# A change to a kernel

A Trainium2 kernel in Tile for eight cores. Each change is traced through the code before it is run; then its result is given, and at the end why.

## The inputs

From the reference program:

~~~python
kernel_name = 'mk_seq_postln_d1_jaxref_r8_73e5c8'
~~~

The reference program's inputs, by name, type and shape, before any split over the cores:

~~~text
L0_attn_x: bfloat16 [2, 1024, 256]
L0_attn_w_dkv: bfloat16 [256, 64]
L0_attn_w_kr: bfloat16 [256, 64]
L0_attn_w_uk: bfloat16 [64, 2048]
L0_attn_w_uv: bfloat16 [64, 2048]
L0_attn_w_dq: bfloat16 [256, 192]
L0_attn_w_qr: bfloat16 [192, 1024]
L0_attn_w_uq: bfloat16 [192, 2048]
L0_attn_w_o: bfloat16 [2048, 256]
L0_ffn_w1: bfloat16 [682, 256]
L0_ffn_w3: bfloat16 [682, 256]
L0_ffn_w2: bfloat16 [256, 682]
~~~

## The kernel

This version passes the check below. Lines that stand in the diff are not repeated here, as marked.

~~~python
import numpy as np
import ml_dtypes
from contextlib import ExitStack
import concourse.bass as bass
import concourse.tile as tile
from concourse import mybir
BF = mybir.dt.bfloat16
HF = mybir.dt.float16
F32 = mybir.dt.float32
ACT = mybir.ActivationFunctionType
ALU = mybir.AluOpType
AX = mybir.AxisListType
S = 1024
D = 256
TOK = 256
HID = 682
HS = 86
# ... lines 18 to 23 stand in the diff
        "L0_attn_x": ("core_a", None, None),
        "L0_attn_w_uq": (None, ALL8),
        "L0_attn_w_uk": (None, ALL8),
        "L0_attn_w_uv": (None, ALL8),
        "L0_attn_w_o": (ALL8, None),
        "L0_ffn_w2": (ALL8, None),
    }
def _tables():
    inv = 1.0 / 10000.0 ** (np.arange(0, 64, 2, dtype=np.float32) / 64.0)
    ang = np.arange(S, dtype=np.float32)[:, None] * inv[None, :].astype(np.float32)
    cc = np.repeat(np.cos(ang).T, 2, axis=0)
    ss = np.repeat(np.sin(ang).T, 2, axis=0)
    ss[0::2] *= -1.0
    full = np.stack([np.concatenate([cc, cc]), np.concatenate([ss, ss])], axis=1)
    keys = np.concatenate([full[0:64, :, 0:512], full[64:128, :, 512:1024]], axis=0)
    return np.ascontiguousarray(full).astype(np.float16), np.ascontiguousarray(keys).astype(np.float16)
def kernel(tc: tile.TileContext, ins: dict, outs: list) -> None:
    nc = tc.nc
    x = ins["L0_attn_x"]
    g = lambda n: ins["L0_attn_" + n]
    f = lambda n: ins["L0_ffn_" + n]
    out = outs[0]
    groups = [list(range(8))]
    full_np, keys_np = _tables()
    table = nc.inline_tensor(full_np, name="rope_tab")
    ktable = nc.inline_tensor(keys_np, name="rope_keys")
    eye_h = nc.inline_tensor(np.eye(128, dtype=np.float16), name="eye_h")
    eye_b = nc.inline_tensor(np.eye(128, dtype=ml_dtypes.bfloat16), name="eye_b")
    mk = np.ones((8, 128), np.float32)
    mk[7, 0:6] = 0.0
    mask_t = nc.inline_tensor(mk, name="mask_t")
# ... lines 55 to 63 stand in the diff
        eyeh = cp.tile([128, 128], HF, name="eyeh")
# ... lines 65 to 103 stand in the diff
        for i, n in enumerate(("w1", "w3")):
            nc.sync.dma_start(out=w13[:, i, :], in_=f(n)[bass.ds(hoff, HS), :])
# ... lines 106 to 136 stand in the diff
        def swap(dst, src, eng):
            d = dst.rearrange("p (i two) -> p i two", two=2)
            v = src.rearrange("p (i two) -> p i two", two=2)
            for b in range(2):
                eng.tensor_copy(d[:, :, b], v[:, :, 1 - b])
        wks = cp.tile([128, 2, 64], BF, name="wks")
# ... lines 143 to 236 stand in the diff
        part_all = cp.tile([128, 8, 3], F32, name="part_all")
# ... lines 238 to 297 stand in the diff
            st = wp.tile([128, 6], F32, name="st")
# ... lines 299 to 377 stand in the diff
~~~

## The check

Each version is built for the chip and then run in the instruction-level simulator with its race detector on. The run must end, and the outputs must be finite and agree with the reference within bounds. A version can fail by a data race, a semaphore race, a deadlock, NaN or inf, wrong values, a read of memory that it has not written, or a refusal by the build. The simulator fills memory that was never written with NaN and refuses most reads of bytes that still belong to an earlier tile. Tile gives a tile its slot at its first write; tiles of one tag take their slots in the order in which the code first writes them, while other ready work may be reordered; a deadlock over slots is found when the kernel is built.

## Change 1, to the kernel above

~~~diff
--- before.py
+++ after.py
@@ -18,6 +18,9 @@
 SHIFT = 60.0
 SCALE = float(1.0 / np.sqrt(np.float32(192.0)))
 EPS = 1e-5
+L_LO = float(np.exp(-60.0))
+L_HI = float(np.exp(80.0))
+BIAS = -SHIFT
 ALL8 = ("core_a", "core_b", "hbm")
 def input_shard_spec():
     return {
@@ -55,9 +58,8 @@
     with ExitStack() as es:
         cp = es.enter_context(tc.sbuf_pool(name="const", bufs=1))
         wp = es.enter_context(tc.sbuf_pool(name="work", bufs=2))
-        ppool = es.enter_context(tc.sbuf_pool(name="pt", bufs=4))
+        ppool = es.enter_context(tc.sbuf_pool(name="pt", bufs=5))
         psS = es.enter_context(tc.psum_pool(name="psS", bufs=2))
-        psA = es.enter_context(tc.psum_pool(name="psA", bufs=1))
         psB = es.enter_context(tc.psum_pool(name="psB", bufs=1))
         xb = [cp.tile([128, 4, 256], BF, name=f"xb{i}") for i in range(2)]
         eyeb = cp.tile([128, 128], BF, name="eyeb")
@@ -65,39 +67,34 @@
         wuqs = cp.tile([128, 2, 256], BF, name="wuqs")
         wuks = cp.tile([64, 256], BF, name="wuks")
         wk = cp.tile([128, 2, 192], BF, name="wk")
-        wdq = cp.tile([128, 2, 256], BF, name="wdq")
+        wdq = cp.tile([128, 2, 192], BF, name="wdq")
         kt = cp.tile([128, 2, 512], HF, name="kt")
         qt = cp.tile([128, 2, TOK], HF, name="qt")
         wqr = cp.tile([128, 1024], BF, name="wqr")
-        wqr2 = cp.tile([128, 1024], BF, name="wqr2")
-        wqr2r = cp.tile([128, 1024], BF, name="wqr2r")
+        wqr2 = cp.tile([64, 1024], BF, name="wqr2")
         wqrs = cp.tile([128, 1024], BF, name="wqrs")
+        wqr2s = cp.tile([64, 1024], BF, name="wqr2s")
         wuvs = cp.tile([64, 256], BF, name="wuvs")
         wos = cp.tile([128, 2, 256], BF, name="wos")
         w13 = cp.tile([HS, 2, 256], BF, name="w13")
         w2s = cp.tile([32, 688], BF, name="w2s")
         xo = cp.tile([128, 2, 256], BF, name="xo")
         mask = cp.tile([128, 1], F32, name="mask")
-        nc.sync.dma_start(out=xb[0][:], in_=x[0, 0:512].rearrange("(t p) d -> p t d", p=128))
-        nc.sync.dma_start(out=xb[1][:], in_=x[0, 512:1024].rearrange("(t p) d -> p t d", p=128))
-        nc.scalar.dma_start(out=eyeb[:], in_=eye_b[:, :])
-        nc.scalar.dma_start(out=wuqs[:, 0, :], in_=g("w_uq")[0:128, :])
-        nc.scalar.dma_start(out=wuqs[0:64, 1, :], in_=g("w_uq")[128:192, :])
-        nc.scalar.dma_start(out=wuqs[64:128, 1, :], in_=g("w_uq")[128:192, :])
-        nc.scalar.dma_start(out=wuks[:], in_=g("w_uk")[:, :])
+        nc.sync.dma_start(out=eyeb[:], in_=eye_b[:, :])
+        nc.scalar.dma_start(out=xb[0][:], in_=x[0, 0:512].rearrange("(t p) d -> p t d", p=128))
+        nc.sync.dma_start(out=wuqs[:, 0, :], in_=g("w_uq")[0:128, :])
+        nc.sync.dma_start(out=wuqs[0:64, 1, :], in_=g("w_uq")[128:192, :])
+        nc.sync.dma_start(out=wuks[:], in_=g("w_uk")[:, :])
+        nc.scalar.dma_start(out=xb[1][:], in_=x[0, 512:1024].rearrange("(t p) d -> p t d", p=128))
+        nc.scalar.dma_start(out=wdq[:], in_=g("w_dq").rearrange("(c p) n -> p c n", p=128))
+        nc.scalar.dma_start(out=wqr[:], in_=g("w_qr")[0:128, :])
         nc.sync.dma_start(out=wk[:, :, 0:64], in_=g("w_kr").rearrange("(c p) n -> p c n", p=128))
         nc.sync.dma_start(out=wk[:, :, 64:128], in_=g("w_dkv").rearrange("(c p) n -> p c n", p=128))
-        nc.scalar.dma_start(out=wdq[:, :, 0:192], in_=g("w_dq").rearrange("(c p) n -> p c n", p=128))
-        nc.sync.dma_start(out=wqr[:], in_=g("w_qr")[0:128, :])
         nc.sync.dma_start(out=kt[:], in_=ktable[:, :, :])
-        nc.sync.dma_start(out=wqr2[0:64, :], in_=g("w_qr")[128:192, :])
-        nc.sync.dma_start(out=wqr2r[64:128, :], in_=g("w_qr")[128:192, :])
         pid = nc.sync.partition_id()
         off = (pid % 4) * TOK
+        nc.sync.dma_start(out=wqr2[:], in_=g("w_qr")[128:192, :])
         nc.sync.dma_start(out=qt[:], in_=table[:, :, bass.ds(off, TOK)])
-        nc.sync.dma_start(out=eyeh[:], in_=eye_h[:, :])
-        nc.sync.dma_start(out=wuvs[:], in_=g("w_uv")[:, :])
-        nc.sync.dma_start(out=wos[:], in_=g("w_o").rearrange("(h p) n -> p h n", p=128))
         hoff = nc.s_assert_within(pid * HS - (pid // 7) * 6, 0, HID - HS,
                                   skip_runtime_bounds_check_because="pid <= 7, and pid // 7 takes the last slice back to HID - HS")
         nc.gpsimd.memset(w2s[:, 602:608], 0.0)
@@ -106,31 +103,50 @@
         nc.sync.dma_start(out=w2s[:, 0:602], in_=f("w2")[:, 0:602])
         nc.sync.dma_start(out=w2s[:, 608:688], in_=f("w2")[:, 602:682])
         nc.sync.dma_start(out=mask[:], in_=mask_t[bass.ds(pid, 1), :].rearrange("a p -> p a"))
+        nc.sync.dma_start(out=wuvs[:], in_=g("w_uv")[:, :])
+        nc.sync.dma_start(out=wos[:], in_=g("w_o").rearrange("(h p) n -> p h n", p=128))
+        nc.sync.dma_start(out=eyeh[:], in_=eye_h[:, :])
         nc.sync.dma_start(out=xo[:], in_=x[0, bass.ds(off, TOK), :].rearrange("(t p) d -> p t d", p=128))
         mhalf = cp.tile([128, 1], F32, name="mhalf")
         nc.gpsimd.memset(mhalf[:], -0.5)
         ones = cp.tile([128, 128], F32, name="ones")
         nc.gpsimd.memset(ones[:], 1.0)
-        nshift = cp.tile([128, 1], F32, name="nshift")
-        nc.gpsimd.memset(nshift[:], -SHIFT)
+        warm = cp.tile([128, 1], F32, name="warm")
+        nc.scalar.activation(warm[:], mhalf[:], ACT.Exp)
         pid_pe = nc.tensor.partition_id()
         off_pe = (pid_pe % 4) * TOK
+        es.enter_context(tc.manual_schedule(engines={mybir.EngineType.PE}))
+        def s_tile(dt=F32):
+            return psS.tile([128, 2, 512], dt, name="ps_s")
+        def bank(tag, shape, dt=F32):
+            return psB.tile(shape, dt, name="ps_" + tag)
         wqk_all = cp.tile([128, 8, 256], HF, name="wqk_all")
         wvo_all = cp.tile([128, 8, 256], HF, name="wvo_all")
         wqk_own = cp.tile([128, 256], HF, name="wqk_own")
-        tT = cp.tile([128, 640], BF, name="tT")
-        p = psA.tile([128, 640], BF, name="ps_a")
+        tT = cp.tile([128, 512], BF, name="tT")
+        xT = cp.tile([128, 2, S], BF, name="xT")
+        def x_t(n):
+            p = s_tile(BF)
+            for c in range(2):
+                for t in range(4):
+                    nc.tensor.transpose(p[:, c, t * 128:(t + 1) * 128], xb[n][:, t, c * 128:(c + 1) * 128], eyeb[:])
+            nc.vector.tensor_copy(xT[:, 0, n * 512:(n + 1) * 512], p[:, 0, :])
+            nc.scalar.copy(xT[:, 1, n * 512:(n + 1) * 512], p[:, 1, :])
+        p = bank("L", [128, 512], BF)
         for h in range(2):
-            for r in range(2):
-                nc.tensor.transpose(p[:, (h * 2 + r) * 128:(h * 2 + r + 1) * 128], wuqs[:, r, h * 128:(h + 1) * 128], eyeb[:])
-            nc.tensor.transpose(p[:, 512 + h * 64:576 + h * 64], wuks[:, h * 128:(h + 1) * 128], eyeb[0:64, 0:64])
+            nc.tensor.transpose(p[:, h * 192:h * 192 + 128], wuqs[:, 0, h * 128:(h + 1) * 128], eyeb[:])
+            nc.tensor.transpose(p[:, h * 192 + 128:h * 192 + 192], wuqs[0:64, 1, h * 128:(h + 1) * 128], eyeb[0:64, 0:64])
+            nc.tensor.transpose(p[:, 384 + h * 64:448 + h * 64], wuks[:, h * 128:(h + 1) * 128], eyeb[0:64, 0:64])
         nc.vector.tensor_copy(tT[:], p[:])
-        p = psB.tile([128, 2, 128], F32, name="ps_l")
-        for r in range(2):
-            for h in range(2):
-                nc.tensor.matmul(p[:, r, (1 - h) * 64:(2 - h) * 64], tT[:, (h * 2 + r) * 128:(h * 2 + r + 1) * 128],
-                                 tT[:, 512 + h * 64:576 + h * 64], start=True, stop=True)
-        nc.vector.tensor_copy(wqk_own[:], p[:].rearrange("p r n -> p (r n)"))
+        x_t(0)
+        p = bank("L", [128, 2, 128])
+        for h in range(2):
+            nc.tensor.matmul(p[:, 0, (1 - h) * 64:(2 - h) * 64], tT[:, h * 192:h * 192 + 128], tT[:, 384 + h * 64:448 + h * 64], start=True, stop=True)
+        for h in range(2):
+            nc.tensor.matmul(p[0:64, 1, (1 - h) * 64:(2 - h) * 64], tT[:, h * 192 + 128:h * 192 + 192], tT[:, 384 + h * 64:448 + h * 64], start=True, stop=True)
+        nc.gpsimd.memset(wqk_own[64:128, 128:256], 0.0)
+        nc.vector.tensor_copy(wqk_own[:, 0:128], p[:, 0, :])
+        nc.vector.tensor_copy(wqk_own[0:64, 128:256], p[0:64, 1, :])
         with tc.collective(replica_groups=groups, shared_outs=[wqk_all[:]], sems=1) as cc:
             inc = cc.remote_dma_broadcast_einops(wqk_all[:], wqk_own[:], remote_sem=cc.sems[0], repeat="R p f -> S p R f")
             cc.wait_inc(cc.sems[0], inc, acquire=[wqk_all[:]])
@@ -143,94 +159,114 @@
         for c in range(2):
             swap(wks[:, c, :], wk[:, c, 0:64], nc.gpsimd)
         nc.gpsimd.tensor_copy(wk[:, :, 128:192], wk[:, :, 64:128])
-        nc.gpsimd.tensor_copy(wdq[:, :, 192:256], wdq[:, :, 128:192])
         for hf in range(2):
             sl = slice(hf * 512, hf * 512 + 512)
             swap(wqrs[:, sl], wqr[:, sl], nc.gpsimd)
-            swap(wqr2[64:128, sl], wqr2r[64:128, sl], nc.gpsimd)
-        xT = cp.tile([128, 2, S], BF, name="xT")
-        for n in range(2):
-            p = psS.tile([128, 2, 512], BF, name="ps_s")
+            swap(wqr2s[:, sl], wqr2[:, sl], nc.gpsimd)
+        x_t(1)
+        cq = cp.tile([128, 2, TOK], HF, name="cq")
+        pc = bank("A", [128, 2, 256])
+        for m, mm in ((0, 128), (1, 64)):
             for c in range(2):
-                for t in range(4):
-                    nc.tensor.transpose(p[:, c, t * 128:(t + 1) * 128], xb[n][:, t, c * 128:(c + 1) * 128], eyeb[:])
-            nc.vector.tensor_copy(xT[:, 0, n * 512:(n + 1) * 512], p[:, 0, :])
-            nc.scalar.copy(xT[:, 1, n * 512:(n + 1) * 512], p[:, 1, :])
-        cq = cp.tile([128, 2, TOK], HF, name="cq")
-        pc = psA.tile([128, 2, 256], F32, name="ps_a")
-        for m in range(2):
-            for c in range(2):
-                nc.tensor.matmul(pc[:, m, :], wdq[:, c, m * 128:(m + 1) * 128], xT[:, c, bass.ds(off_pe, TOK)], start=c == 0, stop=c == 1)
-        nc.vector.tensor_copy(cq[:], pc[:])
+                nc.tensor.matmul(pc[0:mm, m, :], wdq[:, c, m * 128:m * 128 + mm], xT[:, c, bass.ds(off_pe, TOK)], start=c == 0, stop=c == 1)
+        nc.vector.tensor_copy(cq[:, 0, :], pc[:, 0, :])
+        nc.scalar.copy(cq[0:64, 1, :], pc[0:64, 1, :])
         kn = cp.tile([128, S], HF, name="kn")
         kf = cp.tile([128, S], HF, name="kf")
-        pk = psS.tile([128, 2, 512], F32, name="ps_s")
+        pk = s_tile()
         for i, wsrc in enumerate((wk, wks)):
             for c in range(2):
                 for n in range(2):
                     nc.tensor.matmul(pk[n * 64:n * 64 + 64, i, :], wsrc[:, c, 0:64], xT[:, c, n * 512:(n + 1) * 512], start=c == 0, stop=c == 1)
-        pl = psS.tile([128, 2, 512], F32, name="ps_s")
+        ta = wp.tile([128, 2, 512], HF, name="kta")
+        nc.vector.tensor_tensor(out=ta[:], in0=pk[:], in1=kt[:], op=ALU.mult)
+        pl = s_tile()
         for n in range(2):
             for c in range(2):
                 nc.tensor.matmul(pl[:, n, :], wk[:, c, 64:192], xT[:, c, n * 512:(n + 1) * 512], start=c == 0, stop=c == 1)
-        ta = wp.tile([128, 2, 512], HF, name="kta")
-        nc.vector.tensor_tensor(out=ta[:], in0=pk[:], in1=kt[:], op=ALU.mult)
         nc.scalar.copy(kn[64:128, :], pl[64:128].rearrange("p n k -> p (n k)"))
         nc.vector.tensor_tensor(out=kn[0:64, 0:512], in0=ta[0:64, 0], in1=ta[0:64, 1], op=ALU.add)
         nc.vector.tensor_tensor(out=kf[64:128, 512:1024], in0=ta[64:128, 0], in1=ta[64:128, 1], op=ALU.add)
+        nc.scalar.copy(kf[0:64, :], pl[0:64].rearrange("p n k -> p (n k)"))
         nc.vector.tensor_copy(kn[0:64, 512:1024], kf[64:128, 512:1024])
         nc.vector.tensor_copy(kf[64:128, 0:512], kn[0:64, 0:512])
-        nc.scalar.copy(kf[0:64, :], pl[0:64].rearrange("p n k -> p (n k)"))
         v1 = cp.tile([128, 8, 65], HF, name="v1")
         nc.gpsimd.memset(v1[:, :, 64:65], 1.0)
         def values():
-            pv = psB.tile([128, 8, 64], F32, name="ps_l")
+            pv = bank("O", [128, 8, 64])
             for t in range(8):
                 for c in range(2):
                     nc.tensor.matmul(pv[:, t, :], xT[:, c, t * 128:(t + 1) * 128], wk[:, c, 64:128], start=c == 0, stop=c == 1)
             nc.vector.tensor_copy(v1[:, :, 0:64], pv[:])
-        olat = cp.tile([128, 2, 16, 64], HF, name="olat")
-        lsum = cp.tile([128, 2, 16], F32, name="lsum")
-        qs = {}
-        def qprep(j):
-            ab = psA.tile([128, 2, 512], F32, name="ps_a")
+        qh = [cp.tile([128, 2, 2, 2, 128], HF, name=f"qh{m}") for m in range(4)]
+        def rope_q(j, early):
+            m, i = divmod(j, 2)
             sl = slice(j * 128, (j + 1) * 128)
-            nc.tensor.matmul(ab[:, 0, 0:256], wqr[:, sl], cq[:, 0, :], start=True, stop=False)
-            nc.tensor.matmul(ab[:, 1, 0:256], wqrs[:, sl], cq[:, 0, :], start=True, stop=False)
-            nc.tensor.matmul(ab[:, 0, 0:256], wqr2[0:64, sl], cq[0:64, 1, :], start=False, stop=True)
-            nc.tensor.matmul(ab[:, 1, 0:256], wqr2[64:128, sl], cq[64:128, 1, :], start=False, stop=True)
-            pq = psB.tile([128, 256], F32, name="ps_l")
+            if early:
+                ab = s_tile()[:, :, 0:256]
+            else:
+                ab = bank("A", [128, 2, 256])[:]
+            for k, (u, w) in enumerate(((wqr, wqr2), (wqrs, wqr2s))):
+                nc.tensor.matmul(ab[:, k, :], u[:, sl], cq[:, 0, :], start=True, stop=False)
+                nc.tensor.matmul(ab[:, k, :], w[:, sl], cq[0:64, 1, :], start=False, stop=True)
+            tq = wp.tile([128, 2, 256], HF, name="qta")
+            nc.vector.tensor_tensor(out=tq[:], in0=ab, in1=qt[:], op=ALU.mult)
+            for par in range(2):
+                r = slice(par * 64, par * 64 + 64)
+                t = tq[r].rearrange("p k (b q) -> p k b q", b=2)
+                eng = nc.vector if early else nc.gpsimd
+                eng.tensor_tensor(out=qh[m][r, :, par, i, :], in0=t[:, 0], in1=t[:, 1], op=ALU.add)
+        def lat_q(j):
+            m, i = divmod(j, 2)
+            pq = bank("L", [128, 2, 128])
             nc.tensor.matmul(pq[:], wqk_all[:, j, 0:128], cq[:, 0, :], start=True, stop=False)
             nc.tensor.matmul(pq[:], wqk_all[0:64, j, 128:256], cq[0:64, 1, :], start=False, stop=True)
-            tq = wp.tile([128, 2, 256], HF, name="qta")
-            nc.vector.tensor_tensor(out=tq[:], in0=ab[:, :, 0:256], in1=qt[:], op=ALU.mult)
-            q = cp.tile([128, 2, 256], HF, name=f"qh{j}")
-            nc.gpsimd.tensor_tensor(out=q[0:64, 0, :], in0=tq[0:64, 0, :], in1=tq[0:64, 1, :], op=ALU.add)
-            nc.gpsimd.tensor_tensor(out=q[64:128, 1, :], in0=tq[64:128, 0, :], in1=tq[64:128, 1, :], op=ALU.add)
-            nc.vector.tensor_copy(q[64:128, 0, :], pq[64:128, :])
-            nc.vector.tensor_copy(q[0:64, 1, :], pq[0:64, :])
-            qs[j] = q
-        pts = {}
-        def scores(h, b):
-            q = qs[h // 2]
-            k = kn if h % 2 == 0 else kf
-            pt = ppool.tile([128, 8, 128], BF, name="ptile")
-            ps = psS.tile([128, 8, 128], F32, name="ps_s")
-            for kb in range(8):
-                nc.tensor.matmul(ps[:, kb, :], k[:, kb * 128:(kb + 1) * 128], q[:, h % 2, b * 128:(b + 1) * 128], start=True, stop=True)
-            nc.scalar.activation(pt[:], ps[:], ACT.Exp, bias=nshift[:], scale=SCALE)
-            pts[h] = pt
-        def pvmm(j, b):
-            po = psB.tile([128, 2, 65], F32, name="ps_o")
+            nc.vector.tensor_copy(qh[m][64:128, :, 0, i, :], pq[64:128])
+            nc.vector.tensor_copy(qh[m][0:64, :, 1, i, :], pq[0:64])
+        olat = [[cp.tile([128, 2, 2, 64], HF, name=f"olat{b}{m}") for m in range(4)] for b in range(2)]
+        lsum = cp.tile([128, 2, 4, 2, 2], F32, name="lsum")
+        pts, pos, accs, oTs = {}, {}, {}, {}
+        def chunk(i):
+            return i // 16, (i // 4) % 4, (i // 2) % 2, i % 2
+        def scores(i):
+            b, m, par, kh = chunk(i)
+            k = kf if par else kn
+            ps = psS.tile([128, 4, 256], F32, name="ps_s")
+            for kb in range(4):
+                kk = (kh * 4 + kb) * 128
+                nc.tensor.matmul(ps[:, kb, :], k[:, kk:kk + 128], qh[m][:, b, par, :, :].rearrange("p i q -> p (i q)"), start=True, stop=True)
+            pt = ppool.tile([128, 4, 2, 128], BF, name="ptile")
+            nc.scalar.activation(pt[:].rearrange("p k i q -> p k (i q)"), ps[:], ACT.Exp, bias=BIAS, scale=SCALE)
+            pts[i] = pt
+        def normalize(po, b, m, par):
+            l = lsum[:, b, m, par, :]
+            nc.vector.tensor_copy(l, po[:, :, 64])
+            nc.vector.tensor_tensor(out=olat[b][m][:, :, par, :], in0=po[:, :, 0:64], in1=l.unsqueeze(2).to_broadcast([128, 2, 64]), op=ALU.divide)
+        def pv(i):
+            b, m, par, kh = chunk(i)
+            if kh == 0:
+                pos[0] = bank("O", [128, 2, 65])
+            po = pos[0]
+            pt = pts.pop(i)
+            for u in range(2):
+                for kb in range(4):
+                    nc.tensor.matmul(po[:, u, :], pt[:, kb, u, :], v1[:, kh * 4 + kb, :], start=kh == 0 and kb == 0, stop=kh == 1 and kb == 3)
+            if kh == 1:
+                normalize(po, b, m, par)
+        def o_t(b, m, tag):
+            p = bank(tag, [128, 2, 128], HF)
             for i in range(2):
-                pt = pts.pop(2 * j + i)
-                for kb in range(8):
-                    nc.tensor.matmul(po[:, i, :], pt[:, kb, :], v1[:, kb, :], start=kb == 0, stop=kb == 7)
-            nc.vector.tensor_copy(lsum[:, b, 2 * j:2 * j + 2], po[:, :, 64])
-            rc = wp.tile([128, 2], F32, name="rc")
-            nc.vector.reciprocal(rc[:], lsum[:, b, 2 * j:2 * j + 2])
-            nc.vector.tensor_tensor(out=olat[:, b, 2 * j:2 * j + 2, :], in0=po[:, :, 0:64],
-                                    in1=rc[:].unsqueeze(2).to_broadcast([128, 2, 64]), op=ALU.mult)
+                nc.tensor.transpose(p[:, i, :], olat[b][m][:, i].rearrange("p h l -> p (h l)"), eyeh[:])
+            oT = wp.tile([128, 2, 128], HF, name="oT")
+            nc.vector.tensor_copy(oT[:], p[:])
+            oTs[b, m] = oT
+        def proj(b, m):
+            if m == 0:
+                accs[b] = bank("C", [128, 256])
+                nc.tensor.matmul(accs[b][:], eyeb[:], xo[:, b, :], start=True, stop=False)
+            oT = oTs.pop((b, m))
+            for i in range(2):
+                nc.tensor.matmul(accs[b][:], oT[:, i, :], wvo_all[:, 2 * m + i, :], start=False, stop=m == 3 and i == 1)
         sc = cp.tile([128, 8], F32, name="sc")
         neg = cp.tile([128, 3], F32, name="neg")
         part = cp.tile([128, 3], F32, name="part")
@@ -238,60 +274,63 @@
         ffn_own = cp.tile([128, 536], BF, name="ffn_own")
         ffn_all = cp.tile([128, 8, 536], BF, name="ffn_all")
         w13T = cp.tile([128, 4, 688], BF, name="w13T")
-        def prep_wvo():
-            wuvT = cp.tile([128, 128], BF, name="wuvT")
-            p = psB.tile([128, 128], BF, name="ps_o")
+        wuvT = cp.tile([128, 128], BF, name="wuvT")
+        wvo_own = cp.tile([128, 256], HF, name="wvo_own")
+        q13 = cp.tile([HS, 2, 256], BF, name="q13")
+        q2 = cp.tile([32, 688], BF, name="q2")
+        def gather(dst, src):
+            with tc.collective(replica_groups=groups, shared_outs=[dst[:]], sems=1) as cc:
+                inc = cc.remote_dma_broadcast_einops(dst[:], src[:], remote_sem=cc.sems[0], repeat="R p f -> S p R f")
+                cc.wait_inc(cc.sems[0], inc, acquire=[dst[:]])
+        def abs_sums():
+            nc.gpsimd.memset(part[:], 0.0)
+            ab = wp.tile([128, 688], BF, name="abscr")
+            for i in range(2):
+                nc.scalar.activation(ab[0:HS, 0:256], w13[:, i, :], ACT.Abs, accum_out=part[0:HS, i:i + 1])
+            nc.scalar.activation(ab[0:32, :], w2s[:], ACT.Abs, accum_out=part[0:32, 2:3])
+            nc.vector.tensor_scalar(out=part[:, 0:2], in0=part[:, 0:2], scalar1=mask[:, 0:1], scalar2=None, op0=ALU.mult)
+            gather(part_all, part)
+        def wvo_a():
+            p = bank("L", [128, 128], BF)
             for h in range(2):
                 nc.tensor.transpose(p[:, h * 64:h * 64 + 64], wuvs[:, h * 128:(h + 1) * 128], eyeb[0:64, 0:64])
             nc.vector.tensor_copy(wuvT[:], p[:])
-            p = psB.tile([128, 256], F32, name="ps_o")
+        def wvo_b():
+            p = bank("L", [128, 256])
             for h in range(2):
                 nc.tensor.matmul(p[h * 64:h * 64 + 64, :], wuvT[:, h * 64:h * 64 + 64], wos[:, h, :], start=True, stop=True)
-            wvo_own = cp.tile([128, 256], HF, name="wvo_own")
             nc.vector.tensor_copy(wvo_own[:], p[:])
-            nc.gpsimd.memset(part[:], 0.0)
-            with nc.allow_low_precision(reason="fp32 sums"):
-                for i in range(2):
-                    nc.vector.tensor_reduce(part[0:HS, i:i + 1], w13[:, i, :], axis=AX.X, op=ALU.add, apply_absolute_value=True)
-                nc.vector.tensor_reduce(part[0:32, 2:3], w2s[:], axis=AX.X, op=ALU.add, apply_absolute_value=True)
-            nc.vector.tensor_scalar(out=part[:, 0:2], in0=part[:, 0:2], scalar1=mask[:, 0:1], scalar2=None, op0=ALU.mult)
-            with tc.collective(replica_groups=groups, shared_outs=[wvo_all[:], part_all[:]], sems=1) as cc:
-                inc = cc.remote_dma_broadcast_einops(wvo_all[:], wvo_own[:], remote_sem=cc.sems[0], repeat="R p f -> S p R f")
-                inc += cc.remote_dma_broadcast_einops(part_all[:], part[:], remote_sem=cc.sems[0], repeat="R p f -> S p R f")
-                cc.wait_inc(cc.sems[0], inc, acquire=[wvo_all[:], part_all[:]])
-        def prep_ffn():
+            gather(wvo_all, wvo_own)
+        def scales():
             tot = wp.tile([128, 3], F32, name="tot")
             nc.vector.tensor_reduce(tot[:], part_all[:].rearrange("p r k -> p k r"), axis=AX.X, op=ALU.add)
-            p3 = psB.tile([128, 3], F32, name="ps_o")
+            p3 = bank("L", [128, 3])
             nc.tensor.matmul(p3[:], ones[:], tot[:], start=True, stop=True)
             nc.vector.tensor_scalar(out=sc[:, 0:3], in0=p3[:], scalar1=1.0 / (HID * D), scalar2=None, op0=ALU.mult)
             nc.vector.tensor_scalar(out=sc[:, 3:6], in0=sc[:, 0:3], scalar1=0.5, scalar2=None, op0=ALU.mult)
             nc.vector.tensor_scalar(out=neg[:], in0=sc[:, 0:3], scalar1=-0.5, scalar2=None, op0=ALU.mult)
             nc.vector.tensor_tensor(out=sc[:, 6:7], in0=sc[:, 0:1], in1=sc[:, 1:2], op=ALU.mult)
             nc.vector.tensor_tensor(out=sc[:, 6:7], in0=sc[:, 6:7], in1=sc[:, 5:6], op=ALU.mult)
-            q13 = cp.tile([HS, 2, 256], BF, name="q13")
-            q2 = cp.tile([32, 688], BF, name="q2")
             for i, (src, dst, n) in enumerate(((w13[:, 0, :], q13[:, 0, :], HS), (w13[:, 1, :], q13[:, 1, :], HS), (w2s[:], q2[:], 32))):
                 lo = wp.tile([128, 688], BF, name="lo")
                 m = src.shape[1]
                 nc.vector.tensor_scalar(out=lo[0:n, 0:m], in0=src, scalar1=neg[0:n, i:i + 1], scalar2=None, op0=ALU.is_lt)
-                nc.vector.tensor_scalar(out=dst, in0=src, scalar1=sc[0:n, 3 + i:4 + i], scalar2=None, op0=ALU.is_gt)
-                nc.vector.tensor_tensor(out=dst, in0=dst, in1=lo[0:n, 0:m], op=ALU.subtract)
-            p = psB.tile([128, 4, HS], BF, name="ps_o")
+                nc.vector.scalar_tensor_tensor(out=dst, in0=src, scalar=sc[0:n, 3 + i:4 + i], in1=lo[0:n, 0:m], op0=ALU.is_gt, op1=ALU.subtract)
+        def ffn_a():
+            p = bank("L", [128, 4, HS], BF)
             for i in range(2):
                 for c in range(2):
                     nc.tensor.transpose(p[:, c * 2 + i, :], q13[:, i, c * 128:(c + 1) * 128], eyeb[0:HS, 0:HS])
             nc.vector.tensor_copy(ffn_own[:, 0:344], p[:].rearrange("p a b -> p (a b)"))
-            p = psB.tile([128, 6, 32], BF, name="ps_o")
+        def ffn_b():
+            p = bank("L", [128, 6, 32], BF)
             for k in range(6):
                 m = min(128, 688 - k * 128)
                 nc.tensor.transpose(p[0:m, k, :], q2[:, k * 128:k * 128 + m], eyeb[0:32, 0:32])
             nc.gpsimd.memset(ffn_own[:, 504:536], 0.0)
             nc.vector.tensor_copy(ffn_own[:, 344:504], p[:, 0:5, :].rearrange("p a b -> p (a b)"))
             nc.vector.tensor_copy(ffn_own[0:48, 504:536], p[0:48, 5, :])
-            with tc.collective(replica_groups=groups, shared_outs=[ffn_all[:]], sems=1) as cc:
-                inc = cc.remote_dma_broadcast_einops(ffn_all[:], ffn_own[:], remote_sem=cc.sems[0], repeat="R p f -> S p R f")
-                cc.wait_inc(cc.sems[0], inc, acquire=[ffn_all[:]])
+            gather(ffn_all, ffn_own)
             for a in range(4):
                 nc.gpsimd.tensor_copy(w13T[:, a, :].rearrange("p (r h) -> p r h", r=8), ffn_all[:, :, a * HS:(a + 1) * HS])
         def layernorm(dst, src):
@@ -299,79 +338,90 @@
             mv = wp.tile([128, 2], F32, name="mv")
             nc.vector.bn_stats(st[:], src)
             nc.vector.bn_aggr(mv[:], st[:])
-            ve = wp.tile([128, 1], F32, name="ve")
-            nc.vector.tensor_scalar(out=ve[:], in0=mv[:, 1:2], scalar1=EPS, scalar2=None, op0=ALU.add)
             rs = wp.tile([128, 1], F32, name="rs")
-            nc.gpsimd.tensor_tensor(out=rs[:], in0=ve[:], in1=mhalf[:, 0:1], op=ALU.pow)
+            nc.gpsimd.tensor_scalar(out=rs[:], in0=mv[:, 1:2], scalar1=EPS, scalar2=-0.5, op0=ALU.add, op1=ALU.pow)
             nc.vector.tensor_scalar(out=dst, in0=src, scalar1=mv[:, 0:1], scalar2=rs[:], op0=ALU.subtract, op1=ALU.mult)
-        every = [cp.tile([128, 8, 256], BF, name=f"every{b}") for b in range(2)]
-        def tail(b):
-            oT = wp.tile([128, 8, 128], HF, name="oT")
-            p = psA.tile([128, 8, 128], HF, name="ps_a")
-            for j in range(8):
-                nc.tensor.transpose(p[:, j, :], olat[:, b, 2 * j:2 * j + 2, :].rearrange("p h l -> p (h l)"), eyeh[:])
-            nc.vector.tensor_copy(oT[:], p[:])
-            p = psA.tile([128, 256], F32, name="ps_a")
-            for j in range(8):
-                nc.tensor.matmul(p[:], oT[:, j, :], wvo_all[:, j, :], start=j == 0, stop=j == 7)
-            xa = wp.tile([128, 256], F32, name="xa")
-            nc.vector.tensor_tensor(out=xa[:], in0=p[:], in1=xo[:, b, :], op=ALU.add)
-            x1 = wp.tile([128, 256], F32, name="x1")
-            layernorm(x1[:], xa[:])
+        every = [cp.tile([128, 8, 256], BF, name="every0"), cp.tile([128, 8, 264], BF, name="every1")]
+        y = [cp.tile([128, 256], BF, name="y0"), cp.tile([128, 264], BF, name="y1")]
+        st8 = {}
+        def t_norm(b):
             x1h = wp.tile([128, 256], HF, name="x1h")
-            nc.vector.tensor_copy(x1h[:], x1[:])
+            layernorm(x1h[:], accs[b][:])
+            st8[b, "x1h"] = x1h
+        def t_tr(b):
             x1T = wp.tile([128, 2, 128], HF, name="x1T")
-            p = psB.tile([128, 2, 128], HF, name="ps_l")
+            p = bank("L", [128, 2, 128], HF)
             for c in range(2):
-                nc.tensor.transpose(p[:, c, :], x1h[:, c * 128:(c + 1) * 128], eyeh[:])
+                nc.tensor.transpose(p[:, c, :], st8[b, "x1h"][:, c * 128:(c + 1) * 128], eyeh[:])
             nc.vector.tensor_copy(x1T[:], p[:])
-            gT = wp.tile([128, 6, 128], BF, name="gT")
-            th = wp.tile([128, 6, 128], F32, name="th")
-            for half in range(2):
-                p = psA.tile([128, 2, 512], F32, name="ps_a")
-                for kk in range(3):
-                    k = half * 3 + kk
-                    m = min(128, 688 - k * 128)
-                    for i in range(2):
-                        for c in range(2):
-                            nc.tensor.matmul(p[0:m, i, kk * 128:(kk + 1) * 128], w13T[:, c * 2 + i, k * 128:k * 128 + m], x1T[:, c, :], start=c == 0, stop=c == 1)
-                for (lo, hi, m) in ((0, 3, 128),) if half == 0 else ((0, 2, 128), (2, 3, 48)):
-                    hs = slice(half * 3 + lo, half * 3 + hi)
-                    h1 = p[0:m, 0, lo * 128:hi * 128].rearrange("p (k t) -> p k t", t=128)
-                    h3 = p[0:m, 1, lo * 128:hi * 128].rearrange("p (k t) -> p k t", t=128)
-                    nc.scalar.activation(th[0:m, hs, :], h1, ACT.Tanh, scale=sc[0:m, 3:4])
-                    nc.vector.scalar_tensor_tensor(out=th[0:m, hs, :], in0=th[0:m, hs, :], scalar=1.0, in1=h1, op0=ALU.add, op1=ALU.mult)
-                    nc.vector.tensor_tensor(out=gT[0:m, hs, :], in0=th[0:m, hs, :], in1=h3, op=ALU.mult)
-            p = psB.tile([128, 256], F32, name="ps_l")
+            st8[b, "x1T"] = x1T
+            st8[b, "gT"] = wp.tile([128, 6, 128], BF, name="gT")
+        def t_up(b, n, wide):
+            x1T, gT = st8[b, "x1T"], st8[b, "gT"]
+            p = s_tile()[:, :, 0:256] if wide else bank("A", [128, 2, 256])[:]
+            for kk in range(2):
+                k = n * 2 + kk
+                m = min(128, 688 - k * 128)
+                for i in range(2):
+                    for c in range(2):
+                        nc.tensor.matmul(p[0:m, i, kk * 128:(kk + 1) * 128], w13T[:, c * 2 + i, k * 128:k * 128 + m], x1T[:, c, :], start=c == 0, stop=c == 1)
+            th = wp.tile([128, 2, 128], F32, name="th")
+            for (lo, hi, m) in ((0, 2, 128),) if n < 2 else ((0, 1, 128), (1, 2, 48)):
+                h1 = p[0:m, 0, lo * 128:hi * 128].rearrange("p (k t) -> p k t", t=128)
+                h3 = p[0:m, 1, lo * 128:hi * 128].rearrange("p (k t) -> p k t", t=128)
+                nc.scalar.activation(th[0:m, lo:hi, :], h1, ACT.Tanh, scale=sc[0:m, 3:4])
+                nc.vector.scalar_tensor_tensor(out=th[0:m, lo:hi, :], in0=th[0:m, lo:hi, :], scalar=1.0, in1=h1, op0=ALU.add, op1=ALU.mult)
+                nc.vector.scalar_tensor_tensor(out=gT[0:m, 2 * n + lo:2 * n + hi, :], in0=th[0:m, lo:hi, :], scalar=sc[0:m, 6:7], in1=h3, op0=ALU.mult, op1=ALU.mult)
+        def t_down(b):
+            gT = st8[b, "gT"]
+            p = bank("L", [128, 256])
+            nc.tensor.matmul(p[:], eyeh[:], st8[b, "x1h"][:], start=True, stop=False)
             for k in range(6):
                 m = min(128, 688 - k * 128)
-                nc.tensor.matmul(p[:], gT[0:m, k, :], ffn_all[0:m, :, 344 + k * 32:376 + k * 32], start=k == 0, stop=k == 5)
-            xa = wp.tile([128, 256], F32, name="xa")
-            nc.vector.scalar_tensor_tensor(out=xa[:], in0=p[:], scalar=sc[:, 6:7], in1=x1[:], op0=ALU.mult, op1=ALU.add)
-            y = cp.tile([128, 256], BF, name=f"y{b}")
-            layernorm(y[:], xa[:])
-            with tc.collective(replica_groups=groups, shared_outs=[every[b][:]], sems=1) as cc:
-                inc = cc.remote_dma_broadcast_einops(every[b][:], y[:], remote_sem=cc.sems[0], repeat="R p f -> S p R f")
-                cc.wait_inc(cc.sems[0], inc, acquire=[every[b][:]])
-            nc.sync.dma_start(out=out[:, :, :].flatten_outer_dims().rearrange("(r b p) n -> b p r n", r=8, b=2)[b], in_=every[b][:])
-        qprep(0)
+                nc.tensor.matmul(p[:], gT[0:m, k, :], ffn_all[0:m, :, 344 + k * 32:376 + k * 32], start=False, stop=k == 5)
+            layernorm(y[b][:, 0:256], p[:])
+        def flags():
+            ok = wp.tile([128, 16, 2], F32, name="ok")
+            l = lsum[:].rearrange("p b m h i -> p (b m h i)")
+            o = ok[:].rearrange("p a b -> p (a b)")
+            nc.vector.tensor_scalar(out=o, in0=l, scalar1=L_LO, scalar2=None, op0=ALU.is_ge)
+            nc.vector.scalar_tensor_tensor(out=o, in0=l, scalar=L_HI, in1=o, op0=ALU.is_le, op1=ALU.mult)
+            with nc.allow_low_precision(reason="0 or 1"):
+                nc.vector.tensor_reduce(y[1][:, 256:257], o, axis=AX.X, op=ALU.min)
+        def send(b):
+            gather(every[b], y[b])
+            nc.sync.dma_start(out=out[:, :, :].flatten_outer_dims().rearrange("(r b p) n -> b p r n", r=8, b=2)[b], in_=every[b][:, :, 0:256])
+        rope_q(0, True)
         values()
-        for j in range(8):
-            scores(2 * j, 0)
-            if j + 1 < 8:
-                qprep(j + 1)
-            scores(2 * j + 1, 0)
-            if j > 0:
-                pvmm(j - 1, 0)
-            if j == 2:
-                prep_wvo()
-            if j == 4:
-                prep_ffn()
-        for j in range(8):
-            scores(2 * j, 1)
-            scores(2 * j + 1, 1)
-            pvmm((j - 1) % 8, 0 if j == 0 else 1)
-            if j == 1:
-                tail(0)
-        pvmm(7, 1)
-        tail(1)
+        rope_q(1, True)
+        rope_q(2, True)
+        rope_q(3, True)
+        for j in range(4):
+            lat_q(j)
+        scores(0)
+        scores(1)
+        abs_sums()
+        fill = {
+            0: [(rope_q, 4, False)], 1: [(lat_q, 4)], 2: [(rope_q, 5, False)], 3: [(lat_q, 5), (wvo_a,)],
+            4: [(rope_q, 6, False)], 5: [(lat_q, 6), (wvo_b,)], 6: [(rope_q, 7, False)], 7: [(lat_q, 7)],
+            8: [(scales,)], 9: [(o_t, 0, 0, "A")], 10: [(ffn_a,)], 11: [(o_t, 0, 1, "A"), (ffn_b,)], 12: [(proj, 0, 0)],
+            13: [(o_t, 0, 2, "A"), (proj, 0, 1)], 15: [(proj, 0, 2)],
+            17: [(o_t, 0, 3, "A")], 18: [(proj, 0, 3), (t_norm, 0)], 20: [(o_t, 1, 0, "A")], 21: [(t_tr, 0)],
+            22: [(t_up, 0, 0, False)], 23: [(proj, 1, 0)], 24: [(t_up, 0, 1, False), (o_t, 1, 1, "L")],
+            25: [(proj, 1, 1)], 26: [(t_up, 0, 2, False)], 28: [(t_down, 0)], 29: [(o_t, 1, 2, "A"), (send, 0)], 30: [(proj, 1, 2)],
+        }
+        for i in range(32):
+            if i + 2 < 32:
+                scores(i + 2)
+            for fn, *a in fill.get(i, ()):
+                fn(*a)
+            pv(i)
+        o_t(1, 3, "A")
+        proj(1, 3)
+        t_norm(1)
+        t_tr(1)
+        for n in range(3):
+            t_up(1, n, True)
+        flags()
+        t_down(1)
+        send(1)
~~~

### Trace

1. Hunks in order.
 - Constants `L_LO`, `L_HI`, `BIAS`.
 - `ppool` goes from 4 to 5 buffers, and `psA` is removed.
 - Weight tiles: `wdq` narrows to 192, `wqr2` becomes 64 partitions, `wqr2s` is new, and the loads are reordered.
 - `warm` is added, `nshift` is removed, and PE gets a manual schedule.
 - Helpers `s_tile` and `bank` are added. `x_t` is split, and `wqk_own` is built in two parts with a memset.
 - `cq`, the keys and the values move to new banks. `qh` becomes four tiles, with `rope_q` and `lat_q`.
 - Scores run in 32 chunks of four key blocks and two heads. `pv` accumulates over two chunks in tag `ps_O`.
 - `o_t` and `proj` are split, with `accs` in `ps_C`.
 - Absolute sums move to ScalarE, and the FFN preparation is split.
 - `every1` and `y1` widen to 264 columns. `flags` and `send` are new, and the main loop gets a `fill` table.

2. PSUM space. `psS` holds two slots of 2*512*4 = 4096 bytes, which is four banks. `psB` has tags `ps_L`, `ps_A`, `ps_O` and `ps_C` at one bank each. The largest are `[128, 2, 256]` and `[128, 8, 64]` in F32, 2048 bytes each. The total is eight banks, which fits exactly.

3. Narrowed weights: does any matmul read a half that is no longer loaded? `wuqs[0:64, 1, :]` is loaded and read as `wuqs[0:64, 1, ...]`. `wdq[:, c, m * 128:m * 128 + mm]` reaches column 192 at most. `cq[0:64, 1, :]` is written by `nc.scalar.copy(cq[0:64, 1, :], ...)` and read over the same 64 rows. `wqr2s` is written by `swap` on all 64 rows. The right lower quarter of `wqk_own` is zeroed before its broadcast. These reads are all covered.

4. Slot order on the manual PE stream. At i=0, `scores(2)` takes an `ps_s` slot whose earlier reader is the exp of `scores(0)`. That exp needs only earlier matmuls and a free `ptile`. At most three `pts` are outstanding, against five buffers. Heads 4 and 5 are ready after i=3 and first read by `scores(8)` at i=6. Heads 6 and 7 finish at i=7 and are read by `scores(12)` at i=10. For `oT`, the third tile is taken at i=13, after `proj(0, 0)` at i=12 released the first. `accs[1]` takes `ps_C` at i=23, after `t_norm(0)` at i=18. No cycle appears here.

5. Transposes against their producers. `o_t(0, 3)` at i=17 needs chunks 12 to 15, and `pv(15)` came earlier. `o_t(1, 0)` at i=20 needs chunks 16 to 19, also earlier. `o_t(1, 2)` at i=29 needs chunks 24 to 27. `wvo_all` is gathered at i=5 and first used at i=12. The order holds.

6. Operands. GpSimd in `rope_q` adds `tq` and writes `qh`, both in SBUF. In `layernorm` it reads `mv` and writes `rs`, also SBUF. `normalize` divides one PSUM input by an SBUF input. `t_up` gives `scalar_tensor_tensor` one PSUM tensor each time. The Trainium skill (ScalarE: Activation LUTs) gives ACTIVATE bias as an immediate or a per-partition pointer, so `bias=BIAS` suits the engine. How the builder takes a float there is not printed.

7. Accumulation in `rope_q`. With `early=False`, both k live in bank A, but k=0 runs start and stop before k=1 starts. The second start clears only bits of a finished group. This closes.

8. `pv`: can a start in one group harm the other, still open? `po` is `[128, 2, 65]`, so u=0 holds bytes 0 to 259 and u=1 bytes 260 to 519 of the same bank. Chunk 0 has kh=0. For u=0, kb=0 starts and kb 1 to 3 add, with no stop. For u=1, kb=0 then has `start=kh == 0 and kb == 0` true. The Trainium skill (PSUM — Partial Sum Buffer) says such a matmul clears the written bits of the whole 2 KiB bank over its quadrants, leaving the data. All 128 partitions are written, so u=0's bits are clear.

9. Chunk 1 has kh=1. For u=0, kb=0 has start false and the bits are clear, so it overwrites; kb 1 to 3 add. u=0 then holds keys 512 to 1023 only, while u=1 holds all 1024. Column 64, the denominator, suffers the same way. The result stays finite: a softmax over half the keys for every head with u=0. This repeats in all 16 chunk pairs, up to chunks 30 and 31. On the chip it is a wrong-value fault, with no error raised where it happens.

10. Broadcast sources: is every byte sent also written? `gather` reads `src[:]`, the whole tile. `part` is memset first. `wvo_own` is written whole. `ffn_own` gets columns 0:344, 344:504, then 504:536 by memset and a partial copy. Rows 48 to 127 of that last block are never consumed by the down matmul (m=48), yet they are zeroed, so the send itself has its source covered. `y[0]` is 256 wide and `layernorm(y[b][:, 0:256], p[:])` fills it.

11. `y[1]` is `cp.tile([128, 264], BF, name="y1")`. Its writers are `layernorm` on 0:256 and `flags` on `y[1][:, 256:257]`. No memset or copy names columns 257:264, and all uses of `y` stand in the printed hunks. `send(1)` calls `gather(every[1], y[1])`, which reads all 264 columns. Seven columns, 14 bytes in each of 128 partitions, are sent without ever having been written. The output DMA takes only `every[b][:, :, 0:256]`, so those bytes do not reach the output; the broadcast reads them all the same. The pool has one buffer and no other tile has this name, so no earlier writer exists.

12. Ranking. Both faults are on every schedule. The `pv` loss is silent on the chip. The broadcast of `y1` reads unwritten SBUF during the run itself. The forecast is a refused read of never-written memory at the last gather. The `pv` fault is the second candidate.

Verdict before the run: it reads memory that it has not written, or goes out of bounds (chance of passing: 3 in 100).

### Result

The version was refused by the build.

~~~text
AssertionError: tensor_scalar on nc.gpsimd: op0=add and op1=pow must each be one of bypass, add, subtract, mult, max, min, is_equal, is_gt, is_ge, is_le, is_lt, the Pool engine's TENSOR_SCALAR op set (neuron-cc: NCC_IXCG966 "Instruction engine check failed (Pool)"; a bit-vector op pair is a Vector-engine-only form there, NCC_IBIR766). not_equal and the bit-vector ops run on nc.vector.tensor_scalar; divide, pow, mod and abs_max on neither engine's tensor_scalar
~~~

## Trying a fix

The build refuses the Pool line in `layernorm` that computes `rs` by `op0=ALU.add, op1=ALU.pow`: `pow` is outside the printed `TENSOR_SCALAR` set, while `add` is inside it. The change had merged a VectorE add with a Pool `tensor_tensor` power by `mhalf`, a pair that the passing version builds. Moving the merged form to VectorE would not do, since the message excludes `pow` there too. The repair restores that pair in this helper, which serves all four norms; no other printed `tensor_scalar` uses `pow`. The patch also cures the two faults found by the trace. For steps 8 and 9, both chunks are held and one head's eight key blocks are finished before the other head starts. For step 11, columns 257 to 263 of `y[1]` are zeroed.

~~~diff
--- before.py
+++ after.py
@@ -246,12 +246,11 @@
             b, m, par, kh = chunk(i)
             if kh == 0:
-                pos[0] = bank("O", [128, 2, 65])
-            po = pos[0]
-            pt = pts.pop(i)
+                return
+            po = bank("O", [128, 2, 65])
+            pair = (pts.pop(i - 1), pts.pop(i))
             for u in range(2):
-                for kb in range(4):
-                    nc.tensor.matmul(po[:, u, :], pt[:, kb, u, :], v1[:, kh * 4 + kb, :], start=kh == 0 and kb == 0, stop=kh == 1 and kb == 3)
-            if kh == 1:
-                normalize(po, b, m, par)
+                for kb in range(8):
+                    nc.tensor.matmul(po[:, u, :], pair[kb // 4][:, kb % 4, u, :], v1[:, kb, :], start=kb == 0, stop=kb == 7)
+            normalize(po, b, m, par)
         def o_t(b, m, tag):
             p = bank(tag, [128, 2, 128], HF)
@@ -340,8 +339,11 @@
             nc.vector.bn_aggr(mv[:], st[:])
             rs = wp.tile([128, 1], F32, name="rs")
-            nc.gpsimd.tensor_scalar(out=rs[:], in0=mv[:, 1:2], scalar1=EPS, scalar2=-0.5, op0=ALU.add, op1=ALU.pow)
+            ve = wp.tile([128, 1], F32, name="ve")
+            nc.vector.tensor_scalar(out=ve[:], in0=mv[:, 1:2], scalar1=EPS, scalar2=None, op0=ALU.add)
+            nc.gpsimd.tensor_tensor(out=rs[:], in0=ve[:], in1=mhalf[:, 0:1], op=ALU.pow)
             nc.vector.tensor_scalar(out=dst, in0=src, scalar1=mv[:, 0:1], scalar2=rs[:], op0=ALU.subtract, op1=ALU.mult)
         every = [cp.tile([128, 8, 256], BF, name="every0"), cp.tile([128, 8, 264], BF, name="every1")]
         y = [cp.tile([128, 256], BF, name="y0"), cp.tile([128, 264], BF, name="y1")]
+        nc.gpsimd.memset(y[1][:, 257:264], 0.0)
         st8 = {}
         def t_norm(b):
~~~

The add and the power return to forms that built before. Holding a pair keeps at most four `ptile` tiles live, chunks i-1 to i+2, against five buffers, so the PE order should not deadlock. Each start now meets only finished groups in `ps_O`, and the last broadcast has a fully written source. `ve` adds two small slots in SBUF. Lines traced after the first norm have not met the builder, and values under the manual schedule are untested, so a further fault remains possible. Chance of passing: 66 in 100.

The patched version stopped with an error in the simulator.

~~~text
concourse.bass_interp.WorkerFailure: Worker process crashed during simulation: 1 (exit code 1), 2 (exit code 1), 3 (exit code 1), 4 (exit code 1), 5 (exit code 1), 6 (exit code 1), 7 (exit code 1), 8 (exit code 1)
Worker 1 raised NotImplementedError: DVE TensorTensor wait:S[DVE_88]>=37 out=[dt.float16@olat00_264_set:[[256, 128], [128, 2], [1, 64]]] in=[dt.float32@ps_O_415_set:[[130, 128], [65, 2], [1, 64]], dt.float32@lsum_272_set:[[32, 128], [1, 2], [0, 64]]] op=AluOpType.divide  update:S[DVE_88]++1 layer=timed_kernel: divide has no VectorE implementation on trn2 (neuron-cc rejects it); use GpSimd
(The other workers' errors are in this exception's `raised`, and on stderr.)
~~~

### A second try, on top of the first

The first fault is gone: the build passes, and the simulator now stops at another fault that the refusal hid. Worker 1 names a DVE `TensorTensor` with `op=AluOpType.divide`, writing `olat00` from `ps_O` and `lsum`; all eight workers crashed, the other errors being cut. Only `normalize` matches: it divides `po[:, :, 0:64]` by `l`, for `b=0`, `m=0`. The 64 elements are latent columns and the step 0 is the broadcast denominator. The change set this off by replacing `reciprocal` and `mult` with `divide`. Step 6 checked memories, not the operation. The message suggests GpSimd, but `po` lies in PSUM, which the Trainium skill (PSUM — Partial Sum Buffer) closes to that engine. The repair restores `rc` and the multiplication on VectorE. No other printed line uses `ALU.divide`; `lsum` still holds the denominators for `flags`.

~~~diff
--- before.py
+++ after.py
@@ -242,5 +242,7 @@
             l = lsum[:, b, m, par, :]
             nc.vector.tensor_copy(l, po[:, :, 64])
-            nc.vector.tensor_tensor(out=olat[b][m][:, :, par, :], in0=po[:, :, 0:64], in1=l.unsqueeze(2).to_broadcast([128, 2, 64]), op=ALU.divide)
+            rc = wp.tile([128, 2], F32, name="rc")
+            nc.vector.reciprocal(rc[:], l)
+            nc.vector.tensor_tensor(out=olat[b][m][:, :, par, :], in0=po[:, :, 0:64], in1=rc[:].unsqueeze(2).to_broadcast([128, 2, 64]), op=ALU.mult)
         def pv(i):
             b, m, par, kh = chunk(i)
~~~

Both operations stand in the passing version on the same engine, with a PSUM first input and a broadcast SBUF second input. `rc` has two small slots, each released by the following multiplication, so no cycle over slots arises. The FP32 reciprocal adds one rounding, small beside the FP16 output. The simulator has not reached the later tail, the new reductions or the last broadcasts, so a third hidden fault or a value outside the bounds is the remaining risk. Chance of passing: 77 in 100.

The patched version passed the check.

The run confirms that the patched version passes the check; it was not run on a chip. For the check, the patch cures both refused operations. It gives up two fusions, the one-instruction power and the division, and it delays each first chunk's products until its second chunk. The new `pv` order and the zeroed columns of `y[1]` passed together with the rest, and no run tested either alone. One sentence of the second try is too wide: in the passing version only the multiplication has a PSUM first input and a broadcast SBUF second input, while `reciprocal` reads `lsum`, which is SBUF.

## Why change 1 failed

Two operation rules decide the case, and both come from the messages. A Pool `tensor_scalar` takes only the listed operations, and VectorE has no divide between two tensors on trn2. The first stops the build; the second shows only in the simulator, once the build passes.

Before the change, neither rule was touched. The power stood in a Pool `tensor_tensor`, and `olat` came from a VectorE `reciprocal` of the sums followed by a multiplication.

On a chip. The build refuses this version, so no program exists and nothing reaches a chip.

The trace in hindsight. Step 6 missed both refused operations. What it says of their memories is true. It wrote "In `layernorm` it reads `mv` and writes `rs`, also SBUF" and "`normalize` divides one PSUM input by an SBUF input", checking the memories but not the operations. The removed lines were the cue both times: the old code kept the power in `tensor_tensor` with `mhalf`, and used `reciprocal` and `ALU.mult` where the new one divides.

Step 12 then ranked only faults met during a run, so a refusal by the build was never weighed, and its forecast of a refused read did not come.

Two details of the trace are also false, without bearing on the result. Step 1 says that the keys move to new banks, but `pk` and `pl` still come from `psS` under the name `ps_s`. Step 4 calls 4 to 7 heads, but each of these numbers is a value of j, and each j is a pair of heads, one for each value of `par`.

That `pv` starts one group while the other is still open, and that `y[1]` is sent with columns never written, is supported by the code, but no run shows either: both were mended in the first try, before any simulation. The patched version has neither. Its `pv` finishes one group in the bank before the next one starts, and its memset writes `y[1]` past column 256 before the last gather.

To carry over. When a change fuses operations into one instruction or moves one to a different instruction form, check each operation against the set that the engine accepts for that form, as well as the operands' memory. After a build refusal is mended, check the change's other new operations too, since the simulator may refuse one that the build accepted.
